# A change to a kernel

A Trainium2 kernel in Tile for eight cores. Each change is traced through the code before it is run; then its result is given, and at the end why.

## The inputs

From the reference program:

~~~python
kernel_name = 'mk_adj_resnorm_d2_adj_r2_0a1044'
~~~

The reference program's inputs, by name, type and shape, before any split over the cores:

~~~text
x: bfloat16 [128, 128, 128]
adj: bfloat16 [128, 128]
L0_gnn_Wg0: bfloat16 [128, 128]
L0_gnn_bg0: bfloat16 [128]
L0_gnn_Wg1: bfloat16 [128, 128]
L0_gnn_bg1: bfloat16 [128]
L0_gnn_Wih: bfloat16 [4, 512, 128]
L0_gnn_Whh: bfloat16 [4, 512, 128]
L0_gnn_bih: bfloat16 [4, 512]
L0_gnn_bhh: bfloat16 [4, 512]
L1_gnn_W: bfloat16 [3, 128, 128]
L1_gnn_bias: bfloat16 [128]
~~~

## The kernel

This version passes the check below.

~~~python
from contextlib import ExitStack
import concourse.bass as bass
import concourse.tile as tile
from concourse import mybir
from concourse.masks import make_identity
BF = mybir.dt.bfloat16
F32 = mybir.dt.float32
ALU = mybir.AluOpType
ACT = mybir.ActivationFunctionType
P = 128
NB = 16
HB = 4
EPS = 1e-5
def input_shard_spec():
    return {"x": (("core_a", "core_b", "hbm"), None, None)}
def kernel(tc, ins, outs):
    nc = tc.nc
    out = outs[0]
    NH = NB // HB
    with ExitStack() as es:
        cst = es.enter_context(tc.tile_pool(name="cst", bufs=1))
        wk = es.enter_context(tc.tile_pool(name="wk", bufs=3))
        st = es.enter_context(tc.tile_pool(name="st", bufs=4))
        pm = es.enter_context(tc.tile_pool(name="pm", bufs=2, space=bass.MemoryType.PSUM))
        pg = es.enter_context(tc.tile_pool(name="pg", bufs=6, space=bass.MemoryType.PSUM))
        every = [cst.tile([P, 8, HB * P], BF, name=f"every{h}") for h in range(NH)]
        ident = cst.tile([P, P], BF, name="ident")
        make_identity(nc, ident[:])
        adj_sb = cst.tile([P, P], BF, name="adj_sb")
        nc.sync.dma_start(out=adj_sb[:], in_=ins["adj"][:, :])
        x_sb = [cst.tile([P, HB, P], BF, name=f"x{h}") for h in range(NH)]
        def load_x(h):
            nc.sync.dma_start(out=x_sb[h][:], in_=ins["x"][h * HB:(h + 1) * HB].rearrange("b t f -> t b f"))
        load_x(0)
        wg0 = cst.tile([P, P], BF, name="wg0")
        nc.scalar.dma_start(out=wg0[:], in_=ins["L0_gnn_Wg0"][:, :])
        bg0 = cst.tile([2, P], BF, name="bg0")
        for j in range(2):
            nc.scalar.dma_start(out=bg0[j:j + 1, :], in_=ins["L0_gnn_bg0"][:].unsqueeze(0))
        wg1 = cst.tile([P, P], BF, name="wg1")
        nc.scalar.dma_start(out=wg1[:], in_=ins["L0_gnn_Wg1"][:, :])
        bg1 = cst.tile([1, P], BF, name="bg1")
        nc.scalar.dma_start(out=bg1[:], in_=ins["L0_gnn_bg1"][:].unsqueeze(0))
        load_x(1)
        wst = {}
        brow = cst.tile([8, 4, P], BF, name="brow")
        def load_w(p):
            for nm in ("Wih", "Whh"):
                if nm == "Whh" and p == 0:
                    continue
                t = cst.tile([P, 4, P], BF, name=f"st{nm}{p}")
                nc.sync.dma_start(out=t[:], in_=ins["L0_gnn_" + nm][p].rearrange("(g r) f -> r g f", r=P))
                wst[nm, p] = t
        load_w(0)
        for j, nm in enumerate(("bih", "bhh")):
            src = ins["L0_gnn_" + nm].rearrange("p (g r) -> g p r", r=P)
            nc.scalar.dma_start(out=brow[4 * j:4 * j + 4], in_=src)
        load_x(2)
        load_x(3)
        for p in range(1, 4):
            load_w(p)
        w1 = cst.tile([P, 3, P], BF, name="w1")
        nc.sync.dma_start(out=w1[:], in_=ins["L1_gnn_W"].rearrange("k f o -> f k o"))
        b1 = cst.tile([1, P], BF, name="b1")
        nc.scalar.dma_start(out=b1[:], in_=ins["L1_gnn_bias"][:].unsqueeze(0))
        cc = es.enter_context(tc.collective(
            replica_groups=[list(range(8))], shared_outs=[e[:] for e in every], sems=NH))
        ones = cst.tile([P, P], BF, name="ones")
        nc.vector.memset(ones[:], 1.0)
        negp = cst.tile([2, 1], F32, name="negp")
        nc.gpsimd.iota(negp[:], pattern=[[0, 1]], base=0, channel_multiplier=-1,
                       allow_small_or_imprecise_dtypes=True)
        ptr = pm.tile([P, P], BF, name="ptr", tag="m")
        nc.tensor.transpose(ptr[:], adj_sb[:], ident[:])
        adjT = cst.tile([P, P], BF, name="adjT")
        nc.vector.tensor_copy(adjT[:], ptr[:])
        prs = pm.tile([2, P], F32, name="prs", tag="m")
        nc.tensor.matmul(prs[:], lhsT=ones[:, 0:2], rhs=adjT[:], start=True, stop=True)
        rhi = cst.tile([2, P], BF, name="rhi")
        nc.vector.tensor_copy(rhi[:], prs[:])
        rs = cst.tile([2, HB, P], BF, name="rs")
        nc.vector.scalar_tensor_tensor(out=rs[:], in0=rhi[:].unsqueeze(1).to_broadcast([2, HB, P]),
                                       scalar=negp[:, 0:1],
                                       in1=prs[:].unsqueeze(1).to_broadcast([2, HB, P]),
                                       op0=ALU.mult, op1=ALU.add)
        bg1r = cst.tile([1, HB, P], BF, name="bg1r")
        nc.vector.tensor_copy(bg1r[:], bg1[:].unsqueeze(1).to_broadcast([1, HB, P]))
        sel8 = cst.tile([8, 4], BF, name="sel8")
        nc.vector.tensor_add(sel8[:], ident[0:8, 0:4], ident[0:8, 4:8])
        biasT = cst.tile([P, 4, 4], F32, name="biasT")
        wT = {}
        def prep_bias():
            pb = pm.tile([P, 4, 4], F32, name="pb", tag="m")
            for p in range(4):
                nc.tensor.matmul(pb[:, p, :], lhsT=brow[:, p, :], rhs=sel8[:], start=True, stop=True)
            nc.vector.tensor_copy(biasT[:], pb[:])
        def prep_w(p):
            for nm in ("Wih", "Whh"):
                if (nm, p) not in wst:
                    continue
                pt = pm.tile([P, 4, P], BF, name="pt", tag="m")
                for g in range(4):
                    nc.tensor.transpose(pt[:, g, :], wst[nm, p][:, g, :], ident[:])
                t = cst.tile([P, 4, P], BF, name=f"T{nm}{p}")
                nc.vector.tensor_copy(t[:], pt[:])
                wT[nm, p] = t
        H = [cst.tile([P, 2 * HB, P], BF, name=f"H{g}") for g in range(2)]
        late = {}
        def consts_late():
            mhalf = cst.tile([P, HB], F32, name="mhalf")
            nc.gpsimd.memset(mhalf[:], -0.5)
            ez = cst.tile([P, 2, 192], BF, name="ez")
            nc.gpsimd.memset(ez[:], 0.0)
            for j in range(2):
                nc.gpsimd.tensor_copy(ez[:, j, 64:128], ident[:].rearrange("p (m j) -> p j m", j=2)[:, j, :])
            am = cst.tile([P, 3, P], BF, name="am")
            for k, (op, sg_) in enumerate(((ALU.is_equal, 1), (ALU.is_gt, 1), (ALU.is_gt, -1))):
                nc.gpsimd.affine_select(out=am[:, k, :], in_=adjT[:], pattern=[[-sg_, P]], compare_op=op,
                                        fill=0.0, base=0, channel_multiplier=sg_)
            ar = cst.tile([P, 3, 2, 64], BF, name="ar")
            for k in range(3):
                nc.gpsimd.tensor_copy(ar[:, k], am[:, k, :].rearrange("p (m j) -> p j m", j=2))
            ws = st.tile([P, 3], F32, name="ws")
            nc.vector.reduce_sum(ws[:], w1[:], axis=mybir.AxisListType.X)
            wm = st.tile([P, 3], F32, name="wm")
            nc.vector.tensor_scalar_mul(wm[:], ws[:], 1.0 / P)
            wc = cst.tile([P, 3, P], BF, name="wc")
            nc.vector.tensor_sub(wc[:], w1[:], wm[:].unsqueeze(2).to_broadcast([P, 3, P]))
            bs = st.tile([1, 1], F32, name="bs")
            nc.vector.reduce_sum(bs[:], b1[:], axis=mybir.AxisListType.X)
            bm = st.tile([1, 1], F32, name="bm")
            nc.vector.tensor_scalar_mul(bm[:], bs[:], 1.0 / P)
            b1r = cst.tile([1, HB, P], BF, name="b1r")
            nc.vector.tensor_scalar(out=b1r[:], in0=b1[:].unsqueeze(1).to_broadcast([1, HB, P]),
                                    scalar1=bm[:, 0:1], scalar2=None, op0=ALU.subtract)
            late.update(mhalf=mhalf, ez=ez, ar=ar, wc=wc, b1r=b1r)
        def gnn(g, h):
            xs = x_sb[2 * g + h]
            px = pm.tile([P, HB, P], F32, name="px", tag="m")
            for b in range(HB):
                nc.tensor.matmul(px[:, b, :], lhsT=xs[:, b, :], rhs=adjT[:], start=True, stop=True)
            xa = wk.tile([P, HB, P], BF, name="xa")
            nc.vector.tensor_copy(xa[:], px[:])
            yield
            p1 = pm.tile([P, HB, P], F32, name="p1", tag="m")
            nc.tensor.matmul(p1[:], lhsT=wg0[:], rhs=xa[:], start=True, stop=False)
            nc.tensor.matmul(p1[:], lhsT=bg0[:], rhs=rs[:], start=False, stop=True)
            h1 = wk.tile([P, HB, P], BF, name="h1")
            if g == 0:
                nc.scalar.activation(h1[:], p1[:], ACT.Relu)
            else:
                nc.vector.tensor_scalar_max(h1[:], p1[:], 0.0)
            yield
            p2 = pm.tile([P, HB, P], F32, name="p2", tag="m")
            nc.tensor.matmul(p2[:], lhsT=ones[0:1, :], rhs=bg1r[:], start=True, stop=False, skip_group_check=True)
            for b in range(HB):
                nc.tensor.matmul(p2[:, b, :], lhsT=h1[:, b, :], rhs=wg1[:], start=False, stop=(b == HB - 1),
                                 skip_group_check=True)
            y1 = wk.tile([P, HB, P], BF, name="y1")
            nc.vector.tensor_copy(y1[:], p2[:])
            yield
            p3 = pm.tile([P, HB, P], F32, name="p3", tag="m")
            for b in range(HB):
                nc.tensor.matmul(p3[:, b, :], lhsT=y1[:, b, :], rhs=adjT[:], start=True, stop=True)
            hd = H[g][:, h * HB:(h + 1) * HB, :]
            if g == 0:
                nc.scalar.activation(hd, p3[:], ACT.Relu)
            else:
                nc.vector.tensor_scalar_max(hd, p3[:], 0.0)
            yield
        def cell(p, xin, hprev, cprev, hout, n, nb):
            first = hprev is None
            act = {}
            for gate in ((0, 2, 3) if first else (1, 0, 2, 3)):
                ps = pg.tile([P, 512], F32, name="ps", tag="g")
                nc.tensor.matmul(ps[:, 0:n], lhsT=wT["Wih", p][:, gate, :], rhs=xin, start=True, stop=first)
                if not first:
                    nc.tensor.matmul(ps[:, 0:n], lhsT=wT["Whh", p][:, gate, :], rhs=hprev, start=False, stop=True)
                t = wk.tile([P, 512], BF, name="act", tag=f"a{gate}")
                nc.scalar.activation(t[:, 0:n], ps[:, 0:n], ACT.Tanh if gate == 2 else ACT.Sigmoid,
                                     bias=biasT[:, p, gate:gate + 1])
                act[gate] = t
            c = wk.tile([P, 512], BF, name="c", tag="c", bufs=6)
            if first:
                nc.vector.tensor_mul(c[:, 0:n], act[0][:, 0:n], act[2][:, 0:n])
            else:
                u = wk.tile([P, 512], BF, name="u", tag="u")
                nc.gpsimd.tensor_mul(u[:, 0:n], act[1][:, 0:n], cprev[:, 0:n])
                v = wk.tile([P, 512], BF, name="v", tag="v")
                nc.vector.tensor_mul(v[:, 0:n], act[0][:, 0:n], act[2][:, 0:n])
                nc.vector.tensor_add(c[:, 0:n], u[:, 0:n], v[:, 0:n])
            th = wk.tile([P, 512], BF, name="th", tag="th")
            nc.scalar.activation(th[:, 0:n], c[:, 0:n], ACT.Tanh)
            nc.vector.tensor_mul(hout, act[3][:, 0:n].rearrange("p (b w) -> p b w", b=nb),
                                 th[:, 0:n].rearrange("p (b w) -> p b w", b=nb))
            return c
        def lstm(g):
            h = H[g]
            for q in range(2):
                hs = h[:, HB * q:HB * (q + 1), :]
                cell(0, hs, None, None, hs, 512, HB)
                yield
            for p in range(1, 4):
                s = p + 1
                nw = P // s
                nb = 2 * HB
                n = nb * nw
                win = h[:, :, 0:nw * s].rearrange("p b (w s) -> p b w s", s=s)
                hp, c = None, None
                for k in range(s):
                    if k == s - 1:
                        ho = win[:, :, :, k]
                    else:
                        ht = wk.tile([P, 512], BF, name="ht", tag="ht")
                        ho = ht[:, 0:n].rearrange("p (b w) -> p b w", b=nb)
                    c = cell(p, win[:, :, :, k], hp, c, ho, n, nb)
                    hp = ho
                    yield
        def rstd(ps):
            stt = st.tile([P, HB, 6], F32, name="stt")
            mv = st.tile([P, HB, 2], F32, name="mv")
            for b in range(HB):
                nc.vector.bn_stats(out=stt[:, b, :], in_=ps[:, b, :])
            for b in range(HB):
                nc.vector.bn_aggr(out=mv[:, b, :], in_=stt[:, b, :])
            ve = st.tile([P, HB], F32, name="ve")
            nc.vector.tensor_scalar(out=ve[:], in0=mv[:, :, 1], scalar1=EPS, scalar2=None, op0=ALU.add)
            r = st.tile([P, HB], F32, name="r")
            nc.gpsimd.tensor_tensor(out=r[:], in0=ve[:], in1=late["mhalf"][:], op=ALU.pow)
            return mv, r
        def fin(g, h):
            hh = 2 * g + h
            ps = pm.tile([P, HB, P], F32, name="pl", tag="m")
            nc.tensor.matmul(ps[:], lhsT=ident[:], rhs=x_sb[hh][:], start=True, stop=False, skip_group_check=True)
            for b in range(HB):
                nc.tensor.matmul(ps[:, b, :], lhsT=H[g][:, h * HB + b, :], rhs=ident[:], start=False,
                                 stop=(b == HB - 1), skip_group_check=True)
            mv, r = rstd(ps)
            x1 = wk.tile([P, HB, P], BF, name="x1")
            for b in range(HB):
                nc.vector.tensor_scalar(out=x1[:, b, :], in0=ps[:, b, :], scalar1=mv[:, b, 0:1],
                                        scalar2=r[:, b:b + 1], op0=ALU.subtract, op1=ALU.mult)
            yield
            ez, ar, wc = late["ez"], late["ar"], late["wc"]
            q = wk.tile([P, 6, HB, 64], BF, name="q", bufs=2)
            for b in range(HB):
                pq = pm.tile([P, 6, 64], F32, name="pq", tag="m")
                nc.tensor.matmul(pq[:], lhsT=x1[:, b, :], rhs=ar[:].rearrange("p k j m -> p (k j m)"),
                                 start=True, stop=True)
                if b % 2:
                    nc.vector.tensor_copy(q[:, :, b, :], pq[:])
                else:
                    nc.scalar.copy(q[:, :, b, :], pq[:])
            yield
            po = pm.tile([P, HB, P], F32, name="po", tag="m")
            nc.tensor.matmul(po[:], lhsT=ones[0:1, :], rhs=late["b1r"][:], start=True, stop=False,
                             skip_group_check=True)
            for pr in range(2):
                for j in range(2):
                    o = po[:, 2 * pr + j, :]
                    nc.tensor.matmul(o, lhsT=ez[:, j, 64:192], rhs=x1[:, 2 * pr, :], start=False, stop=False,
                                     skip_group_check=True)
                    nc.tensor.matmul(o, lhsT=ez[:, j, 0:128], rhs=x1[:, 2 * pr + 1, :], start=False, stop=False,
                                     skip_group_check=True)
                    for k in range(3):
                        nc.tensor.matmul(o, lhsT=q[:, 2 * k + j, 2 * pr:2 * pr + 2, :].rearrange("p b m -> p (b m)"),
                                         rhs=wc[:, k, :], start=False, stop=(k == 2), skip_group_check=True)
            _, r2 = rstd(po)
            ob = wk.tile([P, HB, P], BF, name="ob")
            nc.vector.tensor_mul(ob[:], po[:], r2[:].unsqueeze(2).to_broadcast([P, HB, P]))
            yield
            cc.remote_dma_broadcast_einops(every[hh][:], ob[:], remote_sem=cc.sems[hh], repeat="R p b f -> S p R (b f)")
            cc.wait_inc(cc.sems[hh], 16, acquire=[every[hh][:]])
            for r in range(8):
                dst = out[r * NB + hh * HB:r * NB + (hh + 1) * HB].rearrange("(a c) (m j) f -> (c m) a (j f)", a=2, j=2)
                nc.sync.dma_start(out=dst, in_=every[hh][:, r, :].rearrange("p (a e) -> p a e", a=2))
            yield
        def run(it, k=None):
            n = 0
            for _ in it:
                n += 1
                if n == k:
                    return
        a0, a1 = gnn(0, 0), gnn(0, 1)
        for i in range(4):
            run(a0, 1)
            run(a1, 1)
            if i == 1:
                prep_bias()
                prep_w(0)
        A, B = lstm(0), lstm(1)
        run(A, 1)
        b0, b1_ = gnn(1, 0), gnn(1, 1)
        run(b0, 2)
        run(A, 1)
        prep_w(1)
        run(b0)
        run(b1_)
        run(A, 1)
        run(B, 1)
        run(A, 1)
        prep_w(2)
        run(B, 1)
        run(A, 1)
        consts_late()
        run(B, 1)
        run(A, 1)
        prep_w(3)
        run(B, 1)
        for _ in range(5):
            run(A, 1)
            run(B, 1)
        f0, f1 = fin(0, 0), fin(0, 1)
        run(f0, 1)
        run(B, 1)
        run(f0)
        run(f1, 1)
        run(B, 1)
        run(f1)
        run(A)
        run(B)
        f0, f1 = fin(1, 0), fin(1, 1)
        for _ in range(4):
            run(f0, 1)
            run(f1, 1)
~~~

## The check

Each version is built for the chip and then run in the instruction-level simulator with its race detector on. The run must end, and the outputs must be finite and agree with the reference within bounds. A version can fail by a data race, a semaphore race, a deadlock, NaN or inf, wrong values, a read of memory that it has not written, or a refusal by the build. The simulator fills memory that was never written with NaN and refuses most reads of bytes that still belong to an earlier tile. Tile gives a tile its slot at its first write; tiles of one tag take their slots in the order in which the code first writes them, while other ready work may be reordered; a deadlock over slots is found when the kernel is built.

## Change 1, to the kernel above

~~~diff
--- before.py
+++ after.py
@@ -19,11 +19,16 @@
     NH = NB // HB
     with ExitStack() as es:
         cst = es.enter_context(tc.tile_pool(name="cst", bufs=1))
-        wk = es.enter_context(tc.tile_pool(name="wk", bufs=3))
+        wk = es.enter_context(tc.tile_pool(name="wk", bufs=4))
         st = es.enter_context(tc.tile_pool(name="st", bufs=4))
-        pm = es.enter_context(tc.tile_pool(name="pm", bufs=2, space=bass.MemoryType.PSUM))
-        pg = es.enter_context(tc.tile_pool(name="pg", bufs=6, space=bass.MemoryType.PSUM))
+        pp = es.enter_context(tc.tile_pool(name="pp", bufs=4, space=bass.MemoryType.PSUM))
+        def bank(g, shape, dt=F32):
+            return pp.tile(shape, dt, name=f"ps{g}", tag=f"g{g}")
         every = [cst.tile([P, 8, HB * P], BF, name=f"every{h}") for h in range(NH)]
+        warm = cst.tile([P, 512], BF, name="warm")
+        nc.vector.memset(warm[:], 0.0)
+        wa = cst.tile([P, 1], BF, name="wa")
+        nc.scalar.activation(wa[:], warm[:, 0:1], ACT.Sigmoid)
         ident = cst.tile([P, P], BF, name="ident")
         make_identity(nc, ident[:])
         adj_sb = cst.tile([P, P], BF, name="adj_sb")
@@ -35,12 +40,11 @@
         wg0 = cst.tile([P, P], BF, name="wg0")
         nc.scalar.dma_start(out=wg0[:], in_=ins["L0_gnn_Wg0"][:, :])
         bg0 = cst.tile([2, P], BF, name="bg0")
-        for j in range(2):
-            nc.scalar.dma_start(out=bg0[j:j + 1, :], in_=ins["L0_gnn_bg0"][:].unsqueeze(0))
+        nc.scalar.dma_start(out=bg0[:], in_=ins["L0_gnn_bg0"][:].partition_broadcast(2))
         wg1 = cst.tile([P, P], BF, name="wg1")
         nc.scalar.dma_start(out=wg1[:], in_=ins["L0_gnn_Wg1"][:, :])
-        bg1 = cst.tile([1, P], BF, name="bg1")
-        nc.scalar.dma_start(out=bg1[:], in_=ins["L0_gnn_bg1"][:].unsqueeze(0))
+        bg1 = cst.tile([P, P], BF, name="bg1")
+        nc.scalar.dma_start(out=bg1[:], in_=ins["L0_gnn_bg1"][:].partition_broadcast(P))
         load_x(1)
         wst = {}
         brow = cst.tile([8, 4, P], BF, name="brow")
@@ -55,14 +59,15 @@
         for j, nm in enumerate(("bih", "bhh")):
             src = ins["L0_gnn_" + nm].rearrange("p (g r) -> g p r", r=P)
             nc.scalar.dma_start(out=brow[4 * j:4 * j + 4], in_=src)
+        load_w(1)
         load_x(2)
         load_x(3)
-        for p in range(1, 4):
-            load_w(p)
+        load_w(2)
+        load_w(3)
         w1 = cst.tile([P, 3, P], BF, name="w1")
         nc.sync.dma_start(out=w1[:], in_=ins["L1_gnn_W"].rearrange("k f o -> f k o"))
         b1 = cst.tile([1, P], BF, name="b1")
-        nc.scalar.dma_start(out=b1[:], in_=ins["L1_gnn_bias"][:].unsqueeze(0))
+        nc.sync.dma_start(out=b1[:], in_=ins["L1_gnn_bias"][:].unsqueeze(0))
         cc = es.enter_context(tc.collective(
             replica_groups=[list(range(8))], shared_outs=[e[:] for e in every], sems=NH))
         ones = cst.tile([P, P], BF, name="ones")
@@ -70,45 +75,61 @@
         negp = cst.tile([2, 1], F32, name="negp")
         nc.gpsimd.iota(negp[:], pattern=[[0, 1]], base=0, channel_multiplier=-1,
                        allow_small_or_imprecise_dtypes=True)
-        ptr = pm.tile([P, P], BF, name="ptr", tag="m")
+        for _ in range(10):
+            wp = bank(1, [P, 512])
+            nc.tensor.matmul(wp[:], lhsT=warm[:, 0:P], rhs=warm[:], start=True, stop=True)
+        ptr = bank(0, [P, P], BF)
         nc.tensor.transpose(ptr[:], adj_sb[:], ident[:])
         adjT = cst.tile([P, P], BF, name="adjT")
         nc.vector.tensor_copy(adjT[:], ptr[:])
-        prs = pm.tile([2, P], F32, name="prs", tag="m")
-        nc.tensor.matmul(prs[:], lhsT=ones[:, 0:2], rhs=adjT[:], start=True, stop=True)
-        rhi = cst.tile([2, P], BF, name="rhi")
-        nc.vector.tensor_copy(rhi[:], prs[:])
+        late = {}
+        wT = {}
         rs = cst.tile([2, HB, P], BF, name="rs")
-        nc.vector.scalar_tensor_tensor(out=rs[:], in0=rhi[:].unsqueeze(1).to_broadcast([2, HB, P]),
-                                       scalar=negp[:, 0:1],
-                                       in1=prs[:].unsqueeze(1).to_broadcast([2, HB, P]),
-                                       op0=ALU.mult, op1=ALU.add)
-        bg1r = cst.tile([1, HB, P], BF, name="bg1r")
-        nc.vector.tensor_copy(bg1r[:], bg1[:].unsqueeze(1).to_broadcast([1, HB, P]))
-        sel8 = cst.tile([8, 4], BF, name="sel8")
-        nc.vector.tensor_add(sel8[:], ident[0:8, 0:4], ident[0:8, 4:8])
+        sel = cst.tile([8, 4], BF, name="sel")
+        oh = cst.tile([8, 4, 168], BF, name="oh")
         biasT = cst.tile([P, 4, 4], F32, name="biasT")
-        wT = {}
+        def prep_rs():
+            prs = bank(0, [2, P])
+            nc.tensor.matmul(prs[:], lhsT=ones[:, 0:2], rhs=adjT[:], start=True, stop=True)
+            rhi = cst.tile([2, P], BF, name="rhi")
+            nc.vector.tensor_copy(rhi[:], prs[:])
+            nc.vector.scalar_tensor_tensor(out=rs[:], in0=rhi[:].unsqueeze(1).to_broadcast([2, HB, P]),
+                                           scalar=negp[:, 0:1],
+                                           in1=prs[:].unsqueeze(1).to_broadcast([2, HB, P]),
+                                           op0=ALU.mult, op1=ALU.add)
+            nc.gpsimd.tensor_add(sel[:], ident[0:8, 0:4], ident[0:8, 4:8])
         def prep_bias():
-            pb = pm.tile([P, 4, 4], F32, name="pb", tag="m")
+            pb = bank(1, [P, 4, 4])
             for p in range(4):
-                nc.tensor.matmul(pb[:, p, :], lhsT=brow[:, p, :], rhs=sel8[:], start=True, stop=True)
+                nc.tensor.matmul(pb[:, p, :], lhsT=brow[:, p, :], rhs=sel[:], start=True, stop=True)
             nc.vector.tensor_copy(biasT[:], pb[:])
-        def prep_w(p):
+            for k, gate in enumerate((1, 0, 3, 2)):
+                nc.gpsimd.tensor_copy(oh[:, k, :], sel[:, gate:gate + 1].to_broadcast([8, 168]))
+        def prep_w(p, bg=1, eng=None):
             for nm in ("Wih", "Whh"):
                 if (nm, p) not in wst:
                     continue
-                pt = pm.tile([P, 4, P], BF, name="pt", tag="m")
+                pt = bank(bg, [P, 4, P], BF)
                 for g in range(4):
                     nc.tensor.transpose(pt[:, g, :], wst[nm, p][:, g, :], ident[:])
                 t = cst.tile([P, 4, P], BF, name=f"T{nm}{p}")
-                nc.vector.tensor_copy(t[:], pt[:])
+                if eng == "act":
+                    nc.scalar.copy(t[:], pt[:])
+                else:
+                    nc.vector.tensor_copy(t[:], pt[:])
                 wT[nm, p] = t
         H = [cst.tile([P, 2 * HB, P], BF, name=f"H{g}") for g in range(2)]
-        late = {}
+        xc = [cst.tile([P, HB, P], BF, name=f"xc{h}") for h in range(NH)]
+        cen = cst.tile([P, P], BF, name="cen")
+        mhalf = cst.tile([P, HB], F32, name="mhalf")
+        def centre_x(h):
+            sx = st.tile([P, HB], F32, name="sx")
+            nc.vector.reduce_sum(sx[:], x_sb[h][:], axis=mybir.AxisListType.X)
+            nc.gpsimd.scalar_tensor_tensor(out=xc[h][:], in0=sx[:].unsqueeze(2).to_broadcast([P, HB, P]),
+                                           scalar=-1.0 / P, in1=x_sb[h][:], op0=ALU.mult, op1=ALU.add)
         def consts_late():
-            mhalf = cst.tile([P, HB], F32, name="mhalf")
             nc.gpsimd.memset(mhalf[:], -0.5)
+            nc.gpsimd.tensor_scalar(out=cen[:], in0=ident[:], scalar1=-1.0 / P, scalar2=None, op0=ALU.add)
             ez = cst.tile([P, 2, 192], BF, name="ez")
             nc.gpsimd.memset(ez[:], 0.0)
             for j in range(2):
@@ -125,7 +146,7 @@
             wm = st.tile([P, 3], F32, name="wm")
             nc.vector.tensor_scalar_mul(wm[:], ws[:], 1.0 / P)
             wc = cst.tile([P, 3, P], BF, name="wc")
-            nc.vector.tensor_sub(wc[:], w1[:], wm[:].unsqueeze(2).to_broadcast([P, 3, P]))
+            nc.gpsimd.tensor_sub(wc[:], w1[:], wm[:].unsqueeze(2).to_broadcast([P, 3, P]))
             bs = st.tile([1, 1], F32, name="bs")
             nc.vector.reduce_sum(bs[:], b1[:], axis=mybir.AxisListType.X)
             bm = st.tile([1, 1], F32, name="bm")
@@ -133,33 +154,34 @@
             b1r = cst.tile([1, HB, P], BF, name="b1r")
             nc.vector.tensor_scalar(out=b1r[:], in0=b1[:].unsqueeze(1).to_broadcast([1, HB, P]),
                                     scalar1=bm[:, 0:1], scalar2=None, op0=ALU.subtract)
-            late.update(mhalf=mhalf, ez=ez, ar=ar, wc=wc, b1r=b1r)
-        def gnn(g, h):
-            xs = x_sb[2 * g + h]
-            px = pm.tile([P, HB, P], F32, name="px", tag="m")
+            late.update(ez=ez, ar=ar, wc=wc, b1r=b1r)
+        def gnn(hh):
+            g, h = divmod(hh, 2)
+            xs = x_sb[hh]
+            px = bank(g, [P, HB, P])
             for b in range(HB):
                 nc.tensor.matmul(px[:, b, :], lhsT=xs[:, b, :], rhs=adjT[:], start=True, stop=True)
-            xa = wk.tile([P, HB, P], BF, name="xa")
+            xa = wk.tile([P, HB, P], BF, name="xa", bufs=2)
             nc.vector.tensor_copy(xa[:], px[:])
-            yield
-            p1 = pm.tile([P, HB, P], F32, name="p1", tag="m")
+            if hh == 0:
+                prep_rs()
+            yield
+            p1 = bank(g, [P, HB, P])
             nc.tensor.matmul(p1[:], lhsT=wg0[:], rhs=xa[:], start=True, stop=False)
             nc.tensor.matmul(p1[:], lhsT=bg0[:], rhs=rs[:], start=False, stop=True)
-            h1 = wk.tile([P, HB, P], BF, name="h1")
+            h1 = wk.tile([P, HB, P], BF, name="h1", bufs=2)
             if g == 0:
                 nc.scalar.activation(h1[:], p1[:], ACT.Relu)
             else:
                 nc.vector.tensor_scalar_max(h1[:], p1[:], 0.0)
             yield
-            p2 = pm.tile([P, HB, P], F32, name="p2", tag="m")
-            nc.tensor.matmul(p2[:], lhsT=ones[0:1, :], rhs=bg1r[:], start=True, stop=False, skip_group_check=True)
-            for b in range(HB):
-                nc.tensor.matmul(p2[:, b, :], lhsT=h1[:, b, :], rhs=wg1[:], start=False, stop=(b == HB - 1),
-                                 skip_group_check=True)
-            y1 = wk.tile([P, HB, P], BF, name="y1")
-            nc.vector.tensor_copy(y1[:], p2[:])
-            yield
-            p3 = pm.tile([P, HB, P], F32, name="p3", tag="m")
+            p2 = bank(g, [P, HB, P])
+            for b in range(HB):
+                nc.tensor.matmul(p2[:, b, :], lhsT=h1[:, b, :], rhs=wg1[:], start=True, stop=True)
+            y1 = wk.tile([P, HB, P], BF, name="y1", bufs=2)
+            nc.vector.tensor_add(y1[:], p2[:], bg1[:].unsqueeze(1).to_broadcast([P, HB, P]))
+            yield
+            p3 = bank(g, [P, HB, P])
             for b in range(HB):
                 nc.tensor.matmul(p3[:, b, :], lhsT=y1[:, b, :], rhs=adjT[:], start=True, stop=True)
             hd = H[g][:, h * HB:(h + 1) * HB, :]
@@ -168,54 +190,106 @@
             else:
                 nc.vector.tensor_scalar_max(hd, p3[:], 0.0)
             yield
-        def cell(p, xin, hprev, cprev, hout, n, nb):
+        def cell(g, p, xin, hprev, cprev, hout, n, nb):
             first = hprev is None
             act = {}
             for gate in ((0, 2, 3) if first else (1, 0, 2, 3)):
-                ps = pg.tile([P, 512], F32, name="ps", tag="g")
+                ps = bank(g, [P, 512])
                 nc.tensor.matmul(ps[:, 0:n], lhsT=wT["Wih", p][:, gate, :], rhs=xin, start=True, stop=first)
                 if not first:
                     nc.tensor.matmul(ps[:, 0:n], lhsT=wT["Whh", p][:, gate, :], rhs=hprev, start=False, stop=True)
-                t = wk.tile([P, 512], BF, name="act", tag=f"a{gate}")
+                t = wk.tile([P, 512], BF, name="act", tag=f"a{gate}{g}", bufs=2)
                 nc.scalar.activation(t[:, 0:n], ps[:, 0:n], ACT.Tanh if gate == 2 else ACT.Sigmoid,
                                      bias=biasT[:, p, gate:gate + 1])
                 act[gate] = t
-            c = wk.tile([P, 512], BF, name="c", tag="c", bufs=6)
+            c = wk.tile([P, 512], BF, name="c", tag=f"c{g}", bufs=3)
             if first:
                 nc.vector.tensor_mul(c[:, 0:n], act[0][:, 0:n], act[2][:, 0:n])
             else:
-                u = wk.tile([P, 512], BF, name="u", tag="u")
+                u = wk.tile([P, 512], BF, name="u", tag=f"u{g}", bufs=2)
                 nc.gpsimd.tensor_mul(u[:, 0:n], act[1][:, 0:n], cprev[:, 0:n])
-                v = wk.tile([P, 512], BF, name="v", tag="v")
+                v = wk.tile([P, 512], BF, name="v", tag=f"v{g}", bufs=2)
                 nc.vector.tensor_mul(v[:, 0:n], act[0][:, 0:n], act[2][:, 0:n])
                 nc.vector.tensor_add(c[:, 0:n], u[:, 0:n], v[:, 0:n])
-            th = wk.tile([P, 512], BF, name="th", tag="th")
+            th = wk.tile([P, 512], BF, name="th", tag=f"th{g}", bufs=2)
             nc.scalar.activation(th[:, 0:n], c[:, 0:n], ACT.Tanh)
             nc.vector.tensor_mul(hout, act[3][:, 0:n].rearrange("p (b w) -> p b w", b=nb),
                                  th[:, 0:n].rearrange("p (b w) -> p b w", b=nb))
             return c
-        def lstm(g):
-            h = H[g]
-            for q in range(2):
-                hs = h[:, HB * q:HB * (q + 1), :]
-                cell(0, hs, None, None, hs, 512, HB)
+        def cellm(hh, p, xin, hprev, cg, hout, nw, last):
+            g = hh // 2
+            n = HB * nw
+            first = hprev is None
+            s0 = 1 if first else 0
+            wide = 4 * n <= 512
+            ps = bank(g, [P, 512])
+            gs = ps[:, 0:(4 if wide else 3) * n].rearrange("p (k n) -> p k n", n=n)
+            if wide:
+                gg = gs[:, 3, :]
+                nc.tensor.matmul(gs[:, s0:4, :], lhsT=brow[:, p, :], rhs=oh[:, s0:4, 0:n], start=True, stop=False,
+                                 skip_group_check=True)
+            else:
+                ps2 = bank(g, [P, 512])
+                gg = ps2[:, 0:n]
+                nc.tensor.matmul(gs[:, s0:3, :], lhsT=brow[:, p, :], rhs=oh[:, s0:3, 0:n], start=True, stop=False,
+                                 skip_group_check=True)
+            order = [(k, gate) for k, gate in enumerate((1, 0, 3, 2)) if k >= s0]
+            for k, gate in order:
+                dst = gg if k == 3 else gs[:, k, :]
+                nc.tensor.matmul(dst, lhsT=wT["Wih", p][:, gate, :], rhs=xin, start=(k == 3 and not wide),
+                                 stop=first, skip_group_check=True)
+            if not first:
+                for k, gate in order:
+                    dst = gg if k == 3 else gs[:, k, :]
+                    nc.tensor.matmul(dst, lhsT=wT["Whh", p][:, gate, :], rhs=hprev, start=False, stop=True,
+                                     skip_group_check=True)
+            S = wk.tile([P, 3, 168], BF, name="S", tag=f"S{g}")
+            nc.scalar.activation(S[:, s0:3, 0:n], gs[:, s0:3, :], ACT.Sigmoid)
+            if wide:
+                nc.scalar.activation(cg[:, 1, 0:n], gg, ACT.Tanh)
+            else:
+                nc.scalar.activation(cg[:, 1, 0:n], gg, ACT.Tanh, bias=biasT[:, p, 2:3])
+            cn = wk.tile([P, 2, 168], BF, name="cg", tag=f"cg{g}", bufs=6)
+            if first:
+                nc.vector.tensor_mul(cn[:, 0, 0:n], S[:, 1, 0:n], cg[:, 1, 0:n])
+            else:
+                uv = wk.tile([P, 2, 168], BF, name="uv", tag=f"uv{g}")
+                nc.vector.tensor_mul(uv[:, :, 0:n], S[:, 0:2, 0:n], cg[:, :, 0:n])
+                nc.vector.tensor_add(cn[:, 0, 0:n], uv[:, 0, 0:n], uv[:, 1, 0:n])
+            th = wk.tile([P, 168], BF, name="thm", tag=f"tm{g}")
+            nc.scalar.activation(th[:, 0:n], cn[:, 0, 0:n], ACT.Tanh)
+            nc.vector.tensor_mul(hout, S[:, 2, 0:n].rearrange("p (b w) -> p b w", b=HB),
+                                 th[:, 0:n].rearrange("p (b w) -> p b w", b=HB))
+            return cn
+        def lstm1(hh):
+            hs = H[hh // 2][:, HB * (hh % 2):HB * (hh % 2 + 1), :]
+            cell(hh // 2, 0, hs, None, None, hs, 512, HB)
+            yield
+        def lstm2(g):
+            nb = 2 * HB
+            win = H[g][:].rearrange("p b (w s) -> p b w s", s=2)
+            ht = wk.tile([P, nb, 64], BF, name="ht2", tag="ht2", bufs=2)
+            c = cell(g, 1, win[:, :, :, 0], None, None, ht[:], 512, nb)
+            yield
+            cell(g, 1, win[:, :, :, 1], ht[:], c, win[:, :, :, 1], 512, nb)
+            yield
+        def lstm34(hh, p):
+            g = hh // 2
+            s = p + 1
+            nw = P // s
+            hs = H[g][:, HB * (hh % 2):HB * (hh % 2 + 1), 0:nw * s]
+            win = hs.rearrange("p b (w s) -> p b w s", s=s)
+            hp = None
+            cg = wk.tile([P, 2, 168], BF, name="cg", tag=f"cg{g}", bufs=6)
+            for k in range(s):
+                if k == s - 1:
+                    ho = win[:, :, :, k]
+                else:
+                    ht = wk.tile([P, HB, 42], BF, name="ht", tag=f"ht{g}")
+                    ho = ht[:, :, 0:nw]
+                cg = cellm(hh, p, win[:, :, :, k], hp, cg, ho, nw, k == s - 1)
+                hp = ho
                 yield
-            for p in range(1, 4):
-                s = p + 1
-                nw = P // s
-                nb = 2 * HB
-                n = nb * nw
-                win = h[:, :, 0:nw * s].rearrange("p b (w s) -> p b w s", s=s)
-                hp, c = None, None
-                for k in range(s):
-                    if k == s - 1:
-                        ho = win[:, :, :, k]
-                    else:
-                        ht = wk.tile([P, 512], BF, name="ht", tag="ht")
-                        ho = ht[:, 0:n].rearrange("p (b w) -> p b w", b=nb)
-                    c = cell(p, win[:, :, :, k], hp, c, ho, n, nb)
-                    hp = ho
-                    yield
         def rstd(ps):
             stt = st.tile([P, HB, 6], F32, name="stt")
             mv = st.tile([P, HB, 2], F32, name="mv")
@@ -223,28 +297,24 @@
                 nc.vector.bn_stats(out=stt[:, b, :], in_=ps[:, b, :])
             for b in range(HB):
                 nc.vector.bn_aggr(out=mv[:, b, :], in_=stt[:, b, :])
-            ve = st.tile([P, HB], F32, name="ve")
-            nc.vector.tensor_scalar(out=ve[:], in0=mv[:, :, 1], scalar1=EPS, scalar2=None, op0=ALU.add)
             r = st.tile([P, HB], F32, name="r")
-            nc.gpsimd.tensor_tensor(out=r[:], in0=ve[:], in1=late["mhalf"][:], op=ALU.pow)
-            return mv, r
-        def fin(g, h):
-            hh = 2 * g + h
-            ps = pm.tile([P, HB, P], F32, name="pl", tag="m")
-            nc.tensor.matmul(ps[:], lhsT=ident[:], rhs=x_sb[hh][:], start=True, stop=False, skip_group_check=True)
-            for b in range(HB):
-                nc.tensor.matmul(ps[:, b, :], lhsT=H[g][:, h * HB + b, :], rhs=ident[:], start=False,
+            nc.gpsimd.tensor_scalar(out=r[:], in0=mv[:, :, 1], scalar1=EPS, scalar2=-0.5, op0=ALU.add, op1=ALU.pow)
+            return r
+        def fin(hh):
+            g, h = divmod(hh, 2)
+            ps = bank(g, [P, HB, P])
+            nc.tensor.matmul(ps[:], lhsT=ident[:], rhs=xc[hh][:], start=True, stop=False, skip_group_check=True)
+            for b in range(HB):
+                nc.tensor.matmul(ps[:, b, :], lhsT=H[g][:, h * HB + b, :], rhs=cen[:], start=False,
                                  stop=(b == HB - 1), skip_group_check=True)
-            mv, r = rstd(ps)
-            x1 = wk.tile([P, HB, P], BF, name="x1")
-            for b in range(HB):
-                nc.vector.tensor_scalar(out=x1[:, b, :], in0=ps[:, b, :], scalar1=mv[:, b, 0:1],
-                                        scalar2=r[:, b:b + 1], op0=ALU.subtract, op1=ALU.mult)
+            r = rstd(ps)
+            x1 = wk.tile([P, HB, P], BF, name="x1", bufs=2)
+            nc.vector.tensor_mul(x1[:], ps[:], r[:].unsqueeze(2).to_broadcast([P, HB, P]))
             yield
             ez, ar, wc = late["ez"], late["ar"], late["wc"]
             q = wk.tile([P, 6, HB, 64], BF, name="q", bufs=2)
             for b in range(HB):
-                pq = pm.tile([P, 6, 64], F32, name="pq", tag="m")
+                pq = bank(g, [P, 6, 64])
                 nc.tensor.matmul(pq[:], lhsT=x1[:, b, :], rhs=ar[:].rearrange("p k j m -> p (k j m)"),
                                  start=True, stop=True)
                 if b % 2:
@@ -252,7 +322,7 @@
                 else:
                     nc.scalar.copy(q[:, :, b, :], pq[:])
             yield
-            po = pm.tile([P, HB, P], F32, name="po", tag="m")
+            po = bank(g, [P, HB, P])
             nc.tensor.matmul(po[:], lhsT=ones[0:1, :], rhs=late["b1r"][:], start=True, stop=False,
                              skip_group_check=True)
             for pr in range(2):
@@ -265,8 +335,8 @@
                     for k in range(3):
                         nc.tensor.matmul(o, lhsT=q[:, 2 * k + j, 2 * pr:2 * pr + 2, :].rearrange("p b m -> p (b m)"),
                                          rhs=wc[:, k, :], start=False, stop=(k == 2), skip_group_check=True)
-            _, r2 = rstd(po)
-            ob = wk.tile([P, HB, P], BF, name="ob")
+            r2 = rstd(po)
+            ob = wk.tile([P, HB, P], BF, name="ob", bufs=2)
             nc.vector.tensor_mul(ob[:], po[:], r2[:].unsqueeze(2).to_broadcast([P, HB, P]))
             yield
             cc.remote_dma_broadcast_einops(every[hh][:], ob[:], remote_sem=cc.sems[hh], repeat="R p b f -> S p R (b f)")
@@ -281,45 +351,39 @@
                 n += 1
                 if n == k:
                     return
-        a0, a1 = gnn(0, 0), gnn(0, 1)
+        def weave(*its):
+            its = list(its)
+            while its:
+                its = [i for i in its if next(i, "end") != "end"]
+        def seq(*its):
+            for i in its:
+                yield from i
+        def call(f, *a):
+            f(*a)
+            yield
+        a0, a1 = gnn(0), gnn(1)
         for i in range(4):
             run(a0, 1)
             run(a1, 1)
             if i == 1:
+                prep_w(0, 1, "act")
                 prep_bias()
-                prep_w(0)
-        A, B = lstm(0), lstm(1)
+        run(lstm1(0))
+        b2, b3 = gnn(2), gnn(3)
+        prep_w(1, 1)
+        run(b2, 2)
+        run(lstm1(1))
+        run(b2)
+        A = lstm2(0)
         run(A, 1)
-        b0, b1_ = gnn(1, 0), gnn(1, 1)
-        run(b0, 2)
-        run(A, 1)
-        prep_w(1)
-        run(b0)
-        run(b1_)
-        run(A, 1)
-        run(B, 1)
+        run(lstm1(2))
+        run(b3)
         run(A, 1)
         prep_w(2)
-        run(B, 1)
-        run(A, 1)
         consts_late()
-        run(B, 1)
-        run(A, 1)
+        weave(seq(lstm34(0, 2)), seq(lstm34(1, 2)), seq(lstm1(3), lstm2(1)), call(centre_x, 0))
         prep_w(3)
-        run(B, 1)
-        for _ in range(5):
-            run(A, 1)
-            run(B, 1)
-        f0, f1 = fin(0, 0), fin(0, 1)
-        run(f0, 1)
-        run(B, 1)
-        run(f0)
-        run(f1, 1)
-        run(B, 1)
-        run(f1)
-        run(A)
-        run(B)
-        f0, f1 = fin(1, 0), fin(1, 1)
-        for _ in range(4):
-            run(f0, 1)
-            run(f1, 1)
+        weave(seq(lstm34(0, 3)), seq(lstm34(1, 3)), seq(lstm34(2, 2)), seq(lstm34(3, 2)),
+              seq(call(centre_x, 1), call(centre_x, 2), call(centre_x, 3)))
+        weave(seq(fin(0)), seq(fin(1)), seq(lstm34(2, 3)), seq(lstm34(3, 3)))
+        weave(fin(2), fin(3))
~~~

### Trace

1. Hunks in order.
   - Pools: `wk` goes to 4; `pm`/`pg` become `pp` (bufs=4) with tags `g0`, `g1`. `warm` and `wa` are new.
   - Loads: `bg0` and `bg1` come by `partition_broadcast`, and `bg1` is now [P, P]. `load_w` order changes and `b1` moves to sync.
   - Setup: ten warm matmuls; `prep_rs`, `sel`, `oh`; `prep_w` gains a bank and an engine.
   - New `xc`, `cen`, `centre_x`; `wc` moves to gpsimd.
   - `gnn(hh)` adds its second bias on VectorE. `cell` gets per-group tags.
   - New `cellm`, `lstm1`, `lstm2`, `lstm34`; `rstd` becomes one gpsimd op; `fin` uses `xc` and `cen`.
   - The driver uses `weave`, `seq`, `call`.

2. PSUM room. Two tags times four slots is eight banks. The largest tile is [P, 512] F32, 2 KiB, one bank. `[P, 4, P]` BF is 1 KiB and `[P, 6, 64]` F32 is 1.5 KiB. The eight-bank PSUM is exactly filled, and no second PSUM pool remains.

3. Can bank slots deadlock? A cycle needs a bank whose last reader stands after the first write of the fourth later tile of its tag. Every generator segment reads its banks before `yield`: `px` into `xa`, `ps` into `x1`, each `pq` into `q`, `po` into `ob`. `prep_rs` takes a second g0 bank after `px` has been read. Non-wide `cellm` holds two banks, `ps` first written by the bias matmul, `ps2` by the k=3 matmul. At most two are open per segment against four slots. The ten `wp` tiles have no readers, only a TensorE write each.

4. SBUF slots. `xa` (2): a0, a1, both read in their next segments before gnn(2) writes a third; `h1` and `y1` go the same way. `b2` stops after its second segment with `h1` live while only `lstm1(1)` runs. `c0` (3) carries one value across a yield in `lstm2(0)`. `ht2` has one writer per group. `x1`, `q` and `ob` have two slots, and only fin(0), fin(1), then fin(2), fin(3) use them.

5. The `cg` tag, six slots, two chains per tag. First writes in weave 1 run: chain 0's initial tile by its tanh, then its `cn`; chain 1's initial and its `cn`; then one `cn` per chain per step. Index 6 is chain 0's step-3 or the next weave's first tile; index 0 was last read in chain 0's step 0. Index 7 follows index 1, whose last reader is chain 0's step 1. All readers precede. `ht0` (4): index 4 is chain 0's third `ht` (p=3), index 0 was read in that chain's step 1. No cycle.

6. Is an unwritten half of `cg` read? Step 0: `first` is true, `nc.scalar.activation(cg[:, 1, 0:n], gg, ACT.Tanh` fills half 1, and `cn[:, 0, 0:n]` is `S[:, 1]` times that half; half 0 of the initial tile is never touched. Step 1: tanh fills half 1 of the previous `cn`, whose half 0 was written in step 0; then `uv` reads both halves over 0:n. The final `cn` has an unwritten half 1, read by nobody. `S[:, 0]` is skipped on the first step and read only when not first. That closes it.

7. Accumulation bits in `cellm`. For p=2: nw=42, n=168, 4n=672, so not wide; the bias spans 504 columns, under 512. The bias matmul with `start=True` clears the bank and writes `gs[:, s0:3]`; Wih and Whh add with `start=False`. `ps2` gets its own `start=(k == 3 and not wide)`, true. For p=3: n=128, 4n=512, wide; one `start=True` covers slots s0 to 3 and k=3 has start false. The Trainium skill says a matmul without the first flag adds where the bit is set, and every later destination in `ps` lies inside the bias region. On the first step slot 0 stays unwritten, and `gs[:, s0:3, :]` with s0=1 avoids it. The overlaps order the writes.

8. Gate order. `oh[:, k]` copies `sel[:, gate]` for (1, 0, 3, 2), the same tuple as `order`. So S is (f, i, o) and gg is g; `S[:, 0:2]` times (c, g) gives f·c and i·g. `brow` row 4j+g times `sel` sums bih and bhh. The non-wide tanh uses `biasT[:, p, 2:3]`, gate 2. Wide gets its bias from `oh`. No bias is doubled or dropped.

9. Are names written before use? `rs` and `sel` are written by `prep_rs` in gnn(0)'s first segment, before p1 and before `prep_bias` at i==1. `oh` is filled in `prep_bias`, ahead of every `cellm`. `wT` for p=0,1,2,3 precedes lstm1, lstm2, weave 1, weave 2. `late` and `cen` come from `consts_late`. `xc[0]` is written in weave 1, `xc[1..3]` in weave 2, all ahead of fin(0). The dropped `late["mhalf"]` has no reader left.

10. Order over `H`. lstm2(0) follows lstm1(0) and lstm1(1); both its segments run before weave 1. lstm1(2) follows `run(b2)`; lstm1(3) and lstm2(1) run in sequence after `run(b3)`. lstm34(2, 2) waits for weave 1 to drain, lstm34(2, 3) for weave 2, fin(2) for weave 3. `weave` drops an iterator only on "end"; yielded None stays. Splitting the batch halves is valid since windows lie along the token axis inside each b.

11. Values. Is `bg1` on the right axis? p2 is `h1.T @ wg1`, node by feature, so a row repeated over partitions is the old ones-matmul. In `fin`, `H.T @ cen` subtracts the feature mean; 127/128 and -1/128 are exact in BF. `xc` is x minus its feature mean, rounded once to BF, an error of the size that `x1` has anyway. Variance is still measured by bn ops, so leaving out mv's mean costs only rounding. `r` is (var+EPS)^-0.5 as before.

12. Operand legality. New gpsimd ops (`sel`, `oh`, `cen`, `wc`, `xc`, `r`) all read and write SBUF, keeping the Trainium skill's rule that GpSimd never touches PSUM. `y1` and `x1` take one PSUM input and one SBUF input on VectorE. Whether the builder accepts `scalar_tensor_tensor` on gpsimd, or `partition_broadcast` of a 1-D source, the printed lines do not show; the shapes fit. The broadcast repeats a source, not a destination.

13. Collective. `remote_dma_broadcast_einops` and `wait_inc` keep one semaphore and one `every` per hh, and the hh order stays 0, 1, 2, 3, the same program on each core. fin(0) and fin(1) now alternate, with separate buffers.

14. Weighing. No step leads to a failure. The riskiest new access is `uv` reading both halves of `cg`, closed by the tanh into half 1 just before and the write into half 0 one step earlier. Remaining doubt sits with builder acceptance of the gpsimd forms. The forecast is a pass.

Verdict before the run: it passes the check (chance of passing: 82 in 100).

### Result

The version was refused by the build.

~~~text
ValueError: I-527: Engine Pool is invalid for TensorScalarPtr instruction. Must be DVE. A scalar_tensor_tensor runs only on the Vector engine (DVE), and the compiler refuses the program. Use nc.vector.scalar_tensor_tensor
~~~

## Trying a fix

The message refuses a `scalar_tensor_tensor` that the code gives to Pool: the instruction must run on DVE. The line is in `centre_x`, which change 1 adds: `nc.gpsimd.scalar_tensor_tensor(out=xc[h][:], ...)` computes `sx` times `-1.0 / P` plus `x_sb[h]`. The other `scalar_tensor_tensor`, which writes `rs`, is already on `nc.vector`. Step 12 left this acceptance open and did not find the fault. The repair computes the same expression on the Vector engine. Moving this one line keeps the centring of `x`, its rounding and its place in the weaves; splitting it into two gpsimd operations would add a tile and an instruction. The remaining new gpsimd calls are `tensor_add`, `tensor_copy`, `tensor_sub` and `tensor_scalar`, which the message does not name, so they stay.

~~~diff
--- before.py
+++ after.py
@@ -126,5 +126,5 @@
             sx = st.tile([P, HB], F32, name="sx")
             nc.vector.reduce_sum(sx[:], x_sb[h][:], axis=mybir.AxisListType.X)
-            nc.gpsimd.scalar_tensor_tensor(out=xc[h][:], in0=sx[:].unsqueeze(2).to_broadcast([P, HB, P]),
+            nc.vector.scalar_tensor_tensor(out=xc[h][:], in0=sx[:].unsqueeze(2).to_broadcast([P, HB, P]),
                                            scalar=-1.0 / P, in1=x_sb[h][:], op0=ALU.mult, op1=ALU.add)
         def consts_late():
~~~

The refused operation now runs on the engine that the message requires. Both tensor inputs lie in SBUF and start at partition 0, and Tile orders the new reader of `sx` and the later reader of `xc`. No tile or byte is added. The remaining risk is a second refusal that the first hid, chiefly `tensor_scalar` with `ALU.pow` on gpsimd in `rstd`, or an error in the new `cellm` arithmetic. Both look sound by the code, so a pass is likely. Chance of passing: 84 in 100.

The patched version was refused by the build.

~~~text
AssertionError: tensor_scalar on nc.gpsimd: op0=add and op1=pow must each be one of bypass, add, subtract, mult, max, min, is_equal, is_gt, is_ge, is_le, is_lt, the Pool engine's TENSOR_SCALAR op set (neuron-cc: NCC_IXCG966 "Instruction engine check failed (Pool)"; a bit-vector op pair is a Vector-engine-only form there, NCC_IBIR766). not_equal and the bit-vector ops run on nc.vector.tensor_scalar; divide, pow, mod and abs_max on neither engine's tensor_scalar
~~~

### A second try, on top of the first

The run shows that the first fault is gone: the build no longer names `scalar_tensor_tensor`, and it now refuses another new line that the first refusal hid. The message says that `op0=add and op1=pow` on `nc.gpsimd` lies outside Pool's `tensor_scalar` set, and that `pow` runs on neither engine's `tensor_scalar`. That pair stands only in `rstd`, where change 1 folded the addition of `EPS` and the power into one instruction. Moving it to VectorE cannot cure it. The repair takes the power by `nc.gpsimd.tensor_tensor` from the tile `mhalf`, as the passing kernel did. `consts_late` still fills `mhalf` with -0.5 before any `fin`. The addition alone is in the listed set and stays on gpsimd, in the single-operation form that `cen` uses.

~~~diff
--- before.py
+++ after.py
@@ -299,5 +299,7 @@
                 nc.vector.bn_aggr(out=mv[:, b, :], in_=stt[:, b, :])
             r = st.tile([P, HB], F32, name="r")
-            nc.gpsimd.tensor_scalar(out=r[:], in0=mv[:, :, 1], scalar1=EPS, scalar2=-0.5, op0=ALU.add, op1=ALU.pow)
+            ve = st.tile([P, HB], F32, name="ve")
+            nc.gpsimd.tensor_scalar(out=ve[:], in0=mv[:, :, 1], scalar1=EPS, scalar2=None, op0=ALU.add)
+            nc.gpsimd.tensor_tensor(out=r[:], in0=ve[:], in1=mhalf[:], op=ALU.pow)
             return r
         def fin(hh):
~~~

The addition is in the set that the message prints, and the power has the operands and engine of the version that passed. Tile orders the write of `ve` before its read. The new tag `ve` takes four slots of four F32 values per partition, which is small. What remains is a fault that only the scheduler or the simulator would show, in the two-chain slots of `cg` or in the values; the counts give no sign of one. Chance of passing: 86 in 100.

The patched version passed the check.

The run confirms that both engine faults are gone and that no deadlock, race or wrong value hid behind them in the simulator; the patched version was not run on a chip. The patch cures the fault for the check. It gives up the centring on gpsimd and the one-instruction `r`. The first try's "Both look sound by the code" was false of the `ALU.pow` line. The addition could also stand on VectorE, as in the passing kernel.

## Why change 1 failed

The deciding rules are the build's own: an instruction must exist on the engine that issues it, and each operation of a `tensor_scalar` must be in that engine's set for it. They come from the two messages; fitting shapes and SBUF operands do not satisfy them. Before the change, VectorE ran the only `scalar_tensor_tensor`, for `rs`. The reciprocal root was an addition on VectorE and then a two-tensor power on gpsimd, which is not bound by the refused set. The second refusal was independent of the first and showed only once that was mended.

On a chip. The build refuses this version, so no program exists and nothing reaches a chip.

The trace in hindsight. Step 12 went wrong. It met the exact operation, wrote "Whether the builder accepts `scalar_tensor_tensor` on gpsimd ... the printed lines do not show; the shapes fit", and moved on; step 14 then turned that open question into a forecast of a pass. Step 12 also listed `r` among the new gpsimd operations and checked only its memory, and step 11 checked only its value, so the `add` and `pow` pair was never asked about. Step 14 ranked the `uv` read of `cg` as the riskiest access, although step 6 had closed it and the engine question was still open.

The printed code gave a warning, not a proof: the only earlier `scalar_tensor_tensor` was on `nc.vector`, and the only earlier power was a gpsimd `tensor_tensor`, so nothing that had passed supported either new form. The rules themselves appear first in the messages.

Step 5 also miscounts: each tag carries two chains, each with an initial tile, so after the first four tiles index 6 in weave 1 belongs to a step-2 `cn` of chain 0 (indices 4 and 5 are step 1), not step 3. With three steps at p=2, no step 3 exists there. Index 0 was still read in step 0, so its conclusion stands.

To carry over. When a change moves an instruction to another engine, adds one there or fuses two operations into one, check that this engine runs that instruction with those operations, apart from memory and shape; a `scalar_tensor_tensor` on gpsimd is refused, and so is a `tensor_scalar` with `pow`. A form that no passing line uses on that engine should lower the forecast.
